# A change to a kernel

A Trainium2 kernel in raw Bass. Each change is traced through the code before it is run; then its result is given, and at the end why.

## The inputs

From the reference program:

~~~python
kernel_name = 'mk_flamingo_gated_d2_seqx_r8_5a30d8'
~~~

The reference program's inputs, by name, type and shape:

~~~text
x: float32 [4, 256, 256]
ctx_2048: float32 [4, 256, 256]
g_xattn: float32 [2]
g_ffn: float32 [2]
L0_xattn_Wq: float32 [256, 256]
L0_xattn_bq: float32 [256]
L0_xattn_Wkv: float32 [256, 512]
L0_xattn_bkv: float32 [512]
L0_xattn_Wp: float32 [256, 256]
L0_xattn_bp: float32 [256]
L0_ffn_router_weight: float32 [32, 256]
L0_ffn_e_bias: float32 [32]
L0_ffn_Wg: float32 [32, 176, 256]
L0_ffn_Wu: float32 [32, 176, 256]
L0_ffn_Wd: float32 [32, 256, 176]
L0_ffn_sWg: float32 [352, 256]
L0_ffn_sWu: float32 [352, 256]
L0_ffn_sWd: float32 [256, 352]
L1_ffn_gate_w: float32 [256, 32]
L1_ffn_wg: float32 [32, 256, 96]
L1_ffn_wu: float32 [32, 256, 96]
L1_ffn_wd: float32 [32, 96, 256]
L1_ffn_sg: float32 [256, 192]
L1_ffn_su: float32 [256, 192]
L1_ffn_sd: float32 [192, 256]
~~~

## The kernel

This version passes the check below. Parts that the changes do not touch are left out, as marked.

~~~python
from contextlib import ExitStack
import concourse.bass as bass
from concourse import mybir
F32 = mybir.dt.float32
F16 = mybir.dt.float16
BF16 = mybir.dt.bfloat16
I32 = mybir.dt.int32
U32 = mybir.dt.uint32
ALU = mybir.AluOpType
ACT = mybir.ActivationFunctionType
AX = mybir.AxisListType
P = 128
T = 1024
NT = T // P
D = 256
KD = D // P
BANK = 512
NH = T // BANK
HEADS0, HD0 = 16, 16
Q_PARTS = (0, 0, 0, 1, 1, 1, 2, 2)
K_PARTS = (0, 1, 2, 0, 1, 2, 0, 1)
PAIRS = len(Q_PARTS)
assert PAIRS * HD0 == P and set(zip(Q_PARTS, K_PARTS)) == {(i, j) for i in range(3) for j in range(3)} - {(2, 2)}
K_SLOTS = 5
ROUND = 1.5 * 2.0 ** 23
# ... lines 26 to 28 left out
TH = NT // 2
HT = T // 2
# ... lines 31 to 38 left out
EXPERTS = 32
ROWS = P // EXPERTS
GROUPS, GTOP = 8, 4
TOP = (8, 6)
BLOCKS = tuple((T * k + EXPERTS * (P - 1)) // P for k in TOP)
# ... lines 44 to 50 left out
        self.engine, self.done, self.count = engine, done, 0
# ... lines 52 to 55 left out
def build(nc, a):
    ctx = ExitStack()
    with ctx:
        def sb(name, shape, dt=F32, stack=ctx):
            return stack.enter_context(nc.sbuf_tensor(name, shape, dt))
        def sem(name):
            return ctx.enter_context(nc.semaphore(name))
        psum = ctx.enter_context(nc.psum_tensor("psum", [P, 8, BANK], F32))
        def bank(b, n=1):
            return psum[:, b:b + n, :].rearrange("p b n -> p (b n)")
        def bank16(b, dt):
            return bank(b).bitcast(dt)
        x = sb("x", [P, NT, D])
        xaug = sb("xaug", [P, NT, ROW])
        xn = xaug[:, :, 0:D]
        ctok = sb("ctok", [P, NT, D])
        ctxT = sb("ctxT", [P, KD, T])
        xT = sb("xT", [P, KD, T])
# ... lines 74 to 76 left out
        bp_b = sb("bp_b", [P, D])
        eb_b = sb("eb_b", [P, EXPERTS])
        gates = sb("gates", [P, 4])
        tgate = sb("tgate", [P, 4])
        ident = sb("ident", [P, P])
        ident16 = sb("ident16", [P, P], F16)
        identb = sb("identb", [P, P], BF16)
# ... lines 84 to 111 left out
        mask = sb("mask", [P, NT, EXPERTS])
# ... lines 113 to 125 left out
        low = sb("low", [P, BLOCKS[0]])
# ... lines 127 to 129 left out
        both = sb("both", [P, IDX, 2, EXPERTS])
# ... lines 131 to 138 left out
        before = sb("before", [P, P])
# ... lines 140 to 143 left out
        y_dram = [nc.dram_tensor(f"y_dram{i}", (T * TOP[i] + Y_RING * P, D), F32, kind="Internal").ap() for i in range(2)]
        attention0 = ExitStack()
        kstack = sb("kstack", [P, HEADS0, T], BF16, attention0)
        qstack = sb("qstack", [P, 2, HEADS0, HT], BF16, attention0)
        kflat = kstack[:, :, :].rearrange("p a n -> p (a n)")
        qflat = qstack[:, :, :, :].rearrange("p f a n -> p (f a n)")
        at = {"k": 0, "q": 0}
# ... lines 151 to 154 left out
        wkv_raw = in_stack("k", KD * 2 * D, F32).rearrange("p (k n) -> p k n", k=KD)
        wq_raw = in_stack("k", KD * D, F32).rearrange("p (k n) -> p k n", k=KD)
        vT = in_stack("q", KD * T, F32).rearrange("p (k t) -> p k t", k=KD)
        viT = in_stack("q", KD * T, BF16).rearrange("p (k t) -> p k t", k=KD)
        k_rows = in_stack("q", NT * HEADS0 * K_SLOTS * HD0, BF16).rearrange("p (x r d) -> p x r d", r=K_SLOTS, d=HD0)
        assert max(at.values()) <= HEADS0 * T
        with ExitStack() as prep:
            bq_b = sb("bq_b", [P, D], F32, prep)
            bk_b = sb("bk_b", [P, D], F32, prep)
# ... lines 164 to 166 left out
            amax = sb("amax", [P, NT * HEADS0], F32, prep)
            step_of = sb("step_of", [P, NT * HEADS0], F32, prep)
            inv = sb("inv", [P, NT * HEADS0], F32, prep)
# ... lines 170 to 173 left out
        pT = sb("pT", [P, PT_RING, NT, P], F16, attention0)
        q_rows = sb("q_rows", [P, NT * HEADS0, PAIRS, HD0], BF16, attention0)
        attention0.close()
# ... lines 177 to 182 stand in the diff
        sg = sb("sg", [P, 2, 176])
        h = sb("h", [P, 2, 176])
        hT = sb("hT", [P, 2, D])
# ... lines 186 to 191 left out
        a1nb = sb("a1nb", [P, A1_RING, 4])
        a1sum = sb("a1sum", [P, A1_RING, 4])
        a1rs = sb("a1rs", [P, A1_RING, 4])
# ... lines 195 to 201 stand in the diff
                last = dve.bn_stats(stats[:, i, :], x[:, i, :])
            step(last)
            for i in range(t, t + n):
                last = dve.bn_aggr(mv[:, i, :], stats[:, i, :])
            last.then_inc(done, 1)
        def norm_rstd(pool, step, t, turn, stats_ready, done, spread=1.0, n=2):
            at = slice(t, t + n)
            pool.wait_ge(stats_ready, turn + 1)
            pool.tensor_scalar(shift[:, at], mv[:, at, 0], -1.0, None, ALU.mult)
            step(pool.tensor_scalar(rstd[:, at], mv[:, at, 1], spread, spread * EPS, ALU.mult, ALU.add))
            step(pool.tensor_tensor(rstd[:, at], rstd[:, at], half[:, at], ALU.pow))
            pool.tensor_tensor(shift[:, at], shift[:, at], rstd[:, at], ALU.mult).then_inc(done, 1)
        def norm_apply(act, t, turn, rstd_ready, done, n=2):
            act.wait_ge(rstd_ready, turn + 1)
            for i in range(t, t + n):
                act.activation(xn[:, i, :], x[:, i, :], ACT.Identity, bias=shift[:, i:i + 1],
                               scale=rstd[:, i:i + 1]).then_inc(done, 1)
        c1 = {n: sem("c1_" + n) for n in (
# ... lines 220 to 227 stand in the diff
        by_head = "p t (h d) -> p (t h) d"
        tokh = tok[:, :, :].rearrange(by_head, h=HEADS0)
# ... lines 230 to 246 stand in the diff
            def _(sp):
                for k in range(KD):
                    sp.dma_start(ctxT[:, k, :], a["ctxT"][k * P:(k + 1) * P, :]).then_inc(ld["ctxT"], 16)
                sp.dma_start(x[:, :, :], a["x"].rearrange("(n p) d -> p n d", p=P)).then_inc(ld["x"], 16)
                sp.dma_start(wq_raw, a["Wq"].rearrange("(k p) n -> p k n", p=P)).then_inc(ld["wq"], 16)
                sp.dma_start(bk_b[:, :], a["bk"].partition_broadcast(P)).then_inc(ld["b"], 16)
                sp.dma_start(bv_c[:, :], a["bv"]).then_inc(ld["b"], 16)
                sp.dma_start(bq_b[:, :], a["bq"].partition_broadcast(P)).then_inc(ld["b"], 16)
                sp.dma_start(bp_b[:, :], a["bp"].partition_broadcast(P)).then_inc(ld["b"], 16)
                sp.dma_start(eb_b[:, :], a["e_bias"].partition_broadcast(P)).then_inc(ld["b"], 16)
                sp.dma_start(gates[:, 0:2], a["g_xattn"].partition_broadcast(P)).then_inc(ld["g"], 16)
                sp.dma_start(gates[:, 2:4], a["g_ffn"].partition_broadcast(P)).then_inc(ld["g"], 16)
                sp.dma_start(ctok[:, :, :], a["ctx"].rearrange("(n p) d -> p n d", p=P)).then_inc(ld["ctok"], 16)
                sp.dma_start(wp[:, :, :], a["Wp"].rearrange("(k p) n -> p k n", p=P)).then_inc(ld["wp"], 16)
                sp.dma_start(rw[:, :, :, :], a["rw"].rearrange("l (k p) n -> p l k n", p=P)).then_inc(ld["rw"], 16)
                sp.wait_ge(c1["zeros"], 1)
                for layer in range(2):
                    sp.dma_start(xs_dram[layer].rearrange("(e s) n -> s e n", s=SEG)[0:P],
                                 zeros[:, :].unsqueeze(1).to_broadcast([P, EXPERTS, ROW])).then_inc(padded[layer], 16)
            @block.gpsimd
            def _(pool):
# ... lines 268 to 272 left out
                                        base=0, pattern=[[-1, P]], channel_multiplier=1))
                pool.tensor_copy(ident16[:, :], ident[:, :]).then_inc(c1["ident"], 1)
                pool.tensor_copy(identb[:, :], ident[:, :]).then_inc(c1["ident"], 1)
# ... lines 276 to 289 stand in the diff
                pool.iota(row_no[:, :], pattern=[[0, 1]], base=0, channel_multiplier=1, **small)
                pool.iota(expert_no[:, :], pattern=[[1, EXPERTS]], base=0, channel_multiplier=0, **small)
                pool.iota(expert_row[:, :], pattern=[[SEG, EXPERTS]], base=0, channel_multiplier=0, **small)
# ... lines 293 to 301 left out
            def _(act):
                act.dma_start(wkv_raw, a["Wkv"].rearrange("(k p) n -> p k n", p=P)).then_inc(ld["wkv"], 16)
                act.wait_ge(c1["ident"], 1)
                act.activation(warm[:, :], half[:, :], ACT.Copy)
                def v_out(u):
                    c, n = divmod(u, NH)
                    act.wait_ge(c1["v_ps"], u + 1)
                    act.activation(vT[:, c, n * BANK:(n + 1) * BANK], bank(2 + u % 2), ACT.Identity,
                                   bias=bv_c[:, c:c + 1]).then_inc(c1["v_sb"], 1)
                norm_apply(act, 0, 0, c1["rstd"], c1["xn"])
                norm_apply(act, 2, 1, c1["rstd"], c1["xn"])
                act.wait_ge(ld["b"], 80)
# ... lines 314 to 319 stand in the diff
                for n in range(NH):
                    for k in range(KD):
# ... lines 322 to 329 stand in the diff
                act.activation(k_rows[:, :, 1, :], tokh2, ACT.Copy).then_inc(c1["mid"], 1)
                def stacks(first, last):
                    for i in range(first, last):
                        if STACK_ON_ACT[i]:
                            act.wait_ge(c1["st_ps"], i + 1)
                            stack_out(lambda o, p_: act.activation(o, p_, ACT.Copy), i).then_inc(c1["st_a"], 1)
# ... lines 336 to 345 stand in the diff
                dve.wait_ge(ld["x"], 16)
                for u in range(NT // 2):
                    norm_stats(dve, step, 2 * u, c1["stats"])
                dve.wait_ge(ld["b"], 80)
# ... lines 350 to 356 stand in the diff
                    step(dve.tensor_reduce(amax[:, :], tokh, AX.X, ALU.max, apply_absolute_value=True))
                    if scale != 1.0:
                        step(dve.tensor_scalar(amax[:, :], amax[:, :], scale, None, ALU.mult))
                    step(dve.tensor_scalar(step_of[:, :], amax[:, :], 1.0 / QMAX, SMIN, ALU.mult, ALU.max))
                    step(dve.reciprocal(inv[:, :], step_of[:, :]))
                    if scale != 1.0:
                        step(dve.tensor_scalar(inv[:, :], inv[:, :], scale, None, ALU.mult))
                    step(dve.tensor_tensor(tokh2, tokh, over_dims(inv[:, :]), ALU.mult))
# ... lines 365 to 373 stand in the diff
                def lowest(rows, mid, low, turn):
# ... lines 375 to 384 stand in the diff
                step(dve.tensor_reduce(vmax[:, :], vT, AX.X, ALU.max, apply_absolute_value=True))
# ... lines 386 to 398 stand in the diff
                        if not STACK_ON_ACT[i]:
# ... lines 400 to 440 stand in the diff
                        if u >= 2:
                            pe.wait_ge(c1["v_sb"], u - 1)
                        cols = slice(D + c * P, D + (c + 1) * P)
                        for k in range(KD):
                            last = pe.matmul(bank(2 + u % 2), wkv_raw[:, k, cols], ctxT[:, k, n * BANK:(n + 1) * BANK],
# ... lines 446 to 451 stand in the diff
                        u = n * KD + k
                        for j in range(BANK // P):
                            last = pe.transpose(bank(4 + u)[:, j * P:(j + 1) * P],
                                                xn[:, n * (BANK // P) + j, k * P:(k + 1) * P], ident[:, :])
                        last.then_inc(c1["x_ps"], 1)
                def stack(i):
                    if i >= 4:
                        pe.wait_ge(*stack_copied(i - 4))
                    into = bank16(4 + i % 4, BF16)
                    if i < HEADS0:
                        flat = k_rows.rearrange("p (t h) r d -> p t h (r d)", h=HEADS0)
                        for t in range(NT):
                            at_ = slice(t * P, (t + 1) * P)
                            for side in range(2):
# ... lines 466 to 482 stand in the diff
                        last = pe.transpose(bank16(2 + c, BF16)[:, t * P:(t + 1) * P],
                                            viT[:, c, t * P:(t + 1) * P], identb[:, :])
                    last.then_inc(c1["vt_ps"], 1)
                for i in range(8, HEADS0):
                    stack(i)
                pe.wait_ge(c1["v16"], KD)
                pe.wait_ge(c1["rows"], 2)
                for i in range(HEADS0, STACKS):
                    stack(i)
        UNITS, TILES = (176, 96), (44, 24)
        PART_ROWS, PARTS = (88, 96), (2, 1)
        SHARED = (3, 2)
# ... lines 495 to 501 stand in the diff
            for t in range(NT):
                units += [(layer, "shared", t, part) for part in range(SHARED[layer])]
            units += [(layer, "routed", b, 0) for b in range(BLOCKS[layer])]
        FIRST = (0, NT * SHARED[0] + BLOCKS[0])
        LAST = (FIRST[1], len(units))
# ... lines 507 to 514 left out
        def ends(q):
            layer, kind, _, part = units[q]
# ... lines 517 to 530 left out
        UNIT = [slice(2 * u, 2 * u + 2) for u in range(NT // 2)]
# ... lines 532 to 545 left out
        c2 = {n: sem("c2_" + n) for n in ("max", "scores", "exp", "p16", "out_ps", "rden", "osb", "q_ps", "q")}
        pT_in = [sem(f"c2_pT_in{i}") for i in range(PT_RING)]
# ... lines 548 to 554 stand in the diff
        gu0 = [sem(f"cw_gu0_{i}") for i in range(2)]
        xs_in = [sem(f"xs_in{i}") for i in range(XS_RING)]
# ... lines 557 to 559 left out
        cf = {n: sem("cf_" + n) for n in (
            "xT_ps", "xT_sb", "g_ps", "s", "h", "hT_ps", "hT_sb", "down", "y_ps", "y_sb", "x_sh", "idx", "half", "pe_sum", "sum")}
# ... lines 562 to 576 left out
        with nc.Block() as block:
            @block.sync
            def _(sp):
                def turn(s):
                    sp.wait_ge(c2["p16"], s + 1)
                    if s >= PT_RING:
                        sp.wait_ge(c2["out_ps"], s - PT_RING + 1)
                    sp.dma_start_transpose(pT[:, s % PT_RING, :, :], p16[:, s % P_RING, :]).then_inc(pT_in[s % PT_RING], 16)
                def tiles_in(layer, first, n, done):
                    src = wffn[layer][SHARED[layer] + first:SHARED[layer] + first + n, :, 0:2 * D]
                    at = slice(first * 2 * D, (first + n) * 2 * D)
                    sp.dma_start(W[:, at].rearrange("p (j n) -> p j n", j=n), src.rearrange("j p n -> p j n")).then_inc(done, 16)
                def shared_in(layer):
                    n = SHARED[layer]
                    sp.dma_start(sw[:, 0:n, :], wffn[layer][0:n].rearrange("j p n -> p j n")).then_inc(cw["shared"], 16)
                def table_of(layer, b):
                    n = min(IDX, BLOCKS[layer] - b)
                    _, rows = nc.values_load_multi_w_load_instructions(
# ... lines 595 to 600 left out
                def block_in(layer, b, row, expert):
                    slot = b % XS_RING
# ... lines 603 to 605 left out
                    sp.dma_start(xs[:, slot, :], xs_dram[layer][bass.DynSlice(row, P), :]).then_inc(xs_in[slot], 16)
                    if layer == 0:
                        if b >= XS_RING:
                            sp.wait_ge(cf["down"], unit_of_block(b - XS_RING) + 1)
                        rows = wffn[0][SHARED[0]:, :, 2 * D:].rearrange("j (e c s) n -> j e c s n", e=EXPERTS, s=2)
                        for half in range(2):
                            sp.dma_start(dn[slot][half * TILES[0]:(half + 1) * TILES[0], :, :],
                                         rows[:, bass.DynSlice(expert, 1), :, half, :].rearrange("j e c n -> j (e c) n")
                                         ).then_inc(dn_in[slot], 16)
# ... lines 615 to 622 left out
                def sums_in(layer, t):
# ... lines 624 to 626 left out
                    src = y_dram[layer][t * P * k:(t + 1) * P * k, :].rearrange("(p k) d -> p (k d)", k=k)
                    sp.dma_start(rows_of(layer, t)[:, 0:k * D], src).then_inc(y_in[t], 16)
                def layer_out(layer):
                    for slot in range(Y_RING):
                        sp.wait_ge(y_out[slot], all_scattered(layer, slot))
# ... lines 632 to 649 stand in the diff
                blocks_in(0)
                layer_out(0)
                for t in range(NT):
                    sums_in(0, t)
                shared_in(1)
                for first in range(0, TILES[1], 4):
                    tiles_in(1, first, 4, cw["gu1"])
                sp.wait_ge(cx["pT_ps"], 2 * PAIRS1)
                sp.wait_ge(cf["sum"], NT)
                down1 = wffn[1][SHARED[1]:, :, 2 * D:].rearrange("j (e r) n -> j r e n", r=ROWS)
                for r in range(ROWS):
                    sp.dma_start(dn1[r * TILES[1]:(r + 1) * TILES[1], :, :], down1[:, r, :, :]).then_inc(cw["down1"], 16)
# ... lines 662 to 666 left out
                for u in range(NT // 2):
                    sp.wait_ge(cf["sum"], NT + 2 * u + 2)
                    sp.dma_start(o[:, UNIT[u], :], x[:, UNIT[u], :]).then_inc(stored, 16)
                sp.wait_ge(stored, 16 * (NT // 2))
            @block.tensor
# ... lines 672 to 679 stand in the diff
                        last = pe.matmul(bank(s_bank(s) + n), qstack[:, t // TH, head, t % TH * P:(t % TH + 1) * P],
                                         kstack[:, head, n * BANK:(n + 1) * BANK], start=True, stop=True)
                    last.then_inc(c2["scores"], 1)
                def attend(s):
                    t, head = step_at(s)
                    if head == 0 and t >= 1:
                        pe.wait_ge(c2["osb"], t)
                    pe.wait_ge(*pT_landed(s))
                    out = bank(0)[:, head * HD0:(head + 1) * HD0]
                    for k in range(NT):
                        v = v16[:, k, head * HD0:(head + 1) * HD0]
                        pe.matmul(out, pT[:, s % PT_RING, k, :], v, start=k == 0, stop=False)
                        last = pe.matmul(out, unlift[:, :], v, start=False, stop=k == NT - 1)
# ... lines 693 to 705 stand in the diff
                        pe.wait_ge(cp["ranked"], u)
                    ps = bank(post_bank(0, u))
                    for k in range(KD):
                        for i in range(2):
                            last = pe.transpose(ps[:, k * D + i * P:k * D + (i + 1) * P],
                                                osb[:, (2 * u + i) % TH, k * P:(k + 1) * P], ident[:, :])
                    last.then_inc(cp["o_ps"], 1)
                def project(u):
                    pe.wait_ge(cp["o_sb"], u + 1)
                    ps = bank(post_bank(0, u))
# ... lines 716 to 719 left out
                    last.then_inc(cp["y_ps"], 1)
                def x_transposed(layer, u):
                    pe.wait_ge(cn[2 * layer]["xn"], 2 * u + 2)
                    if layer == 1:
                        pe.wait_ge(cp["ranked"], turn_no(1, u) - 1)
                    ps = bank(post_bank(layer, u))
# ... lines 726 to 729 left out
                    last.then_inc(cp["x_ps"], 1)
                def route(layer, u):
                    pe.wait_ge(cp["x_sb"], turn_no(layer, u))
                    ps = bank(post_bank(layer, u))
# ... lines 734 to 737 left out
                    last.then_inc(cp["route_ps"], 1)
                def rank(layer, u):
                    pe.wait_ge(cp["mask"], turn_no(layer, u))
                    first, second = mask[:, 2 * u, :], mask[:, 2 * u + 1, :]
                    one, two, total = [bank(post_bank(layer, u))[:, i * EXPERTS:(i + 1) * EXPERTS] for i in range(3)]
# ... lines 743 to 746 left out
                    pe.matmul(total, ones[:, :], second, start=False, stop=True).then_inc(cp["rank_ps"], 1)
# ... lines 748 to 755 left out
                def x_block_transposed(q):
                    layer, _, b, _ = units[q]
                    n = block_no(q)
                    slot = b % XS_RING
                    pe.wait_ge(xs_in[slot], 16 * ring_turn(layer, b, XS_RING))
# ... lines 761 to 764 left out
                    ps = bank((7, 0)[n % 2])
# ... lines 766 to 774 left out
                def gate_up(q):
                    layer, kind, index, part = units[q]
                    if q >= 2:
                        pe.wait_ge(cf["h"], q - 1)
# ... lines 779 to 785 stand in the diff
                                             start=k == 0, stop=k == KD - 1)
# ... lines 787 to 794 stand in the diff
                        pe.wait_ge(cf["xT_sb"], n + 1)
                        for k in range(KD):
# ... lines 797 to 800 left out
                def h_transposed(q):
# ... lines 802 to 804 left out
                    _, rows, parts = unit_shape(q)
# ... lines 806 to 808 left out
                def down(q):
                    layer, kind, index, part = units[q]
# ... lines 811 to 814 left out
                    _, rows, parts = unit_shape(q)
                    out = bank(5 + i % 2)[:, 0:D]
                    if kind == "routed" and layer == 0:
                        pe.wait_ge(dn_in[index % XS_RING], 32 * (index // XS_RING + 1))
# ... lines 819 to 828 left out
                def ffn(layer, i):
                    first, end = FIRST[layer], LAST[layer]
# ... lines 831 to 841 left out
                def scores1(n):
                    t = n // 2
                    pe.wait_ge(ld["ctok"], 16)
                    pe.wait_ge(cn[1]["xn"], t + 1)
                    if n >= 2:
                        pe.wait_ge(cx["exp"], n - 1)
                    for m in range(2):
                        for u in range(2):
                            at = (n % 2 * 2 + u) * HD1
                            rows = slice(at, at + HD1)
# ... lines 852 to 946 left out
            def _(act):
                def exp(s):
                    t, head = step_at(s)
# ... lines 950 to 964 left out
                def route_out(layer, u):
                    act.wait_ge(cp["route_ps"], turn_no(layer, u))
                    act.wait_ge(cp["placed"], turn_no(layer, u) - 1)
                    act.activation(score[:, :, :], bank(post_bank(layer, u))[:, 0:2 * EXPERTS].rearrange("p (t e) -> p t e", t=2),
                                   ACT.Tanh, scale=0.5).then_inc(cp["route_sb"], 1)
# ... lines 970 to 991 left out
                def ffn(layer, i):
                    first, end = FIRST[layer], LAST[layer]
# ... lines 994 to 1012 left out
                def inverse_out1(t):
                    act.wait_ge(cx["out_ps"], t + 1)
                    act.activation(inv1[:, :], bank(0)[:, D:2 * D], ACT.Copy, scale=tgate[:, 1:2]).then_inc(cx["inv"], 1)
# ... lines 1016 to 1064 left out
            def _(dve):
                step = Chain(dve, chain["dve"])
                def row_max(s):
                    dve.wait_ge(c2["scores"], s + 1)
                    if s >= S_RING:
                        dve.wait_ge(c2["exp"], s - S_RING + 1)
                    dve.tensor_reduce(nmax[:, s % S_RING:s % S_RING + 1], bank(s_bank(s), 2), AX.X,
                                      ALU.max, negate=True).then_inc(c2["max"], 1)
                def inverse_sum(t):
                    dve.wait_ge(c2["exp"], (t + 1) * HEADS0)
                    dve.reciprocal(rden[:, t, :], esum[:, t, :]).then_inc(c2["rden"], 1)
                def heads(v):
                    return v.rearrange("p (h d) -> p h d", h=HEADS0)
                def tile_out(t):
                    dve.wait_ge(c2["out_ps"], (t + 1) * HEADS0)
                    dve.wait_ge(c2["rden"], t + 1)
                    dve.tensor_tensor(heads(osb[:, t % TH, :]), heads(bank(0)[:, 0:D]),
# ... lines 1082 to 1089 stand in the diff
                    dve.wait_ge(cp["x"], u + 1)
                    norm_stats(dve, step, 2 * u, cn[0]["stats"])
                def over_tokens(v, n):
                    return v.unsqueeze(1).to_broadcast([P, n, EXPERTS])
# ... lines 1094 to 1101 left out
                def choose0(part, u):
                    sc, sf, ch = score[:, :, :], sfc[:, :, :], chosen[:, :, :]
                    if part == 0:
                        dve.wait_ge(cp["route_sb"], turn_no(0, u))
# ... lines 1106 to 1127 left out
                    elif part == 5:
                        pick_marked(chosen, top8, sfc, 2)
                        dve.tensor_tensor(mask[:, UNIT[u], :], sf, ch, ALU.not_equal).then_inc(cp["mask"], 1)
                def choose1(u):
                    dve.wait_ge(cp["route_sb"], turn_no(1, u))
# ... lines 1133 to 1138 left out
                    dve.tensor_tensor(mask[:, UNIT[u], :], mout[:, :, 0:EXPERTS], sc, ALU.not_equal).then_inc(cp["mask"], 1)
                def place(part, layer, u):
# ... lines 1141 to 1143 left out
                    if part == 0:
                        dve.wait_ge(cp["mask"], turn_no(layer, u))
# ... lines 1146 to 1159 left out
                    elif part == 2:
                        dve.wait_ge(cp["rank_ps"], turn_no(layer, u))
                        ps = bank(post_bank(layer, u))
                        step(dve.scalar_tensor_tensor(pos[:, :, :], ps[:, 0:2 * EXPERTS].rearrange("p (t e) -> p t e", t=2), 1.0,
                                                      over_tokens(base[:, u % 2, :], 2), ALU.add, ALU.add))
                        dve.tensor_tensor(base[:, 1 - u % 2, :], base[:, u % 2, :], ps[:, 2 * EXPERTS:3 * EXPERTS],
                                          ALU.add).then_inc(cp["ranked"], 1)
                        step(dve.tensor_tensor(pos[:, :, :], pos[:, :, :], mask[:, here, :], ALU.mult))
                    else:
                        pick_first(pos, posf, 2)
                        dve.tensor_scalar(posi[:, here, 0:k], posf[:, :, 0:k], 1.0, None, ALU.subtract).then_inc(cp["placed"], 1)
                def tables(part, layer):
                    nb = BLOCKS[layer]
                    if part == 0:
                        dve.wait_ge(cp["ranked"], turn_no(layer, 3))
# ... lines 1175 to 1179 left out
                        before_it, own_count, nth, latest, rows = [bv[:, i:i + 1] for i in range(5)]
# ... lines 1181 to 1196 left out
                        dve.tensor_copy(rep[:, :, :], bv[:, 8:12].unsqueeze(2).to_broadcast([P, 4, P])).then_inc(cp["rep"], 1)
                    else:
                        dve.wait_ge(cp["rep_ps"], layer + 1)
                        ps = bank(7)
# ... lines 1201 to 1207 left out
                        dve.scalar_tensor_tensor(filled[:, 0:nb], ps[:, 2 * P:2 * P + nb], row_no[:, :], low[:, 0:nb],
                                                 ALU.is_gt, ALU.mult).then_inc(cp["tab"], 1)
                        dve.wait_ge(cp["tab"], layer + 1)
                def hidden(q):
# ... lines 1212 to 1218 left out
                    if routed(q):
                        by_tile = "p (j r) -> p j r"
                        dve.tensor_tensor(to.rearrange("p (r j) -> p j r", r=ROWS), s_.rearrange(by_tile, r=ROWS),
                                          u_.rearrange(by_tile, r=ROWS), ALU.mult).then_inc(cf["h"], 1)
                    else:
                        dve.tensor_tensor(to, s_, u_, ALU.mult).then_inc(cf["h"], 1)
                def hidden_turned(q):
                    _, rows, parts = unit_shape(q)
# ... lines 1227 to 1229 left out
                    dve.tensor_copy(hT[0:rows, q % 2, 0:parts * P], bank(4)[0:rows, 0:parts * P]).then_inc(cf["hT_sb"], 1)
                def goes_to(layer, b, part):
                    n = min(IDX, BLOCKS[layer] - b)
                    blocks, slots = slice(b, b + n), slice(b % XS_RING, b % XS_RING + n)
# ... lines 1234 to 1242 left out
                    else:
# ... lines 1244 to 1251 left out
                        dve.tensor_copy(idxi[:, slots], idxf[:, blocks]).then_inc(cf["idx"], n)
                def shared_out(q):
                    layer, _, t, _ = units[q]
                    dve.wait_ge(cf["down"], q + 1)
                    dve.scalar_tensor_tensor(x[:, t, :], bank(5 + item(q) % 2)[:, 0:D], tgate[:, 2 + layer:3 + layer], x[:, t, :],
                                             ALU.mult, ALU.add).then_inc(cf["x_sh"], 1)
                def ffn(layer, i):
                    first, end = FIRST[layer], LAST[layer]
# ... lines 1260 to 1275 left out
                def routed_sum(layer, t):
# ... lines 1277 to 1279 left out
                    if layer == 1 and pooled(layer, t):
                        dve.wait_ge(cf["pe_sum"], SUMMED_ON_PE.index(t) + 1)
                        dve.tensor_tensor(x[:, t, :], x[:, t, :], bank(2 + SUMMED_ON_PE.index(t))[:, 0:D],
                                          ALU.add).then_inc(cf["sum"], 1)
# ... lines 1284 to 1294 left out
                    dve.tensor_tensor(x[:, t, :], x[:, t, :], acc[:, t % 2, :], ALU.add).then_inc(cf["sum"], 1)
# ... lines 1296 to 1315 left out
                def tile_out1(t):
                    dve.wait_ge(cx["inv"], t + 1)
                    dve.tensor_tensor(out1[:, :], bank(0)[:, 0:D], inv1[:, :], ALU.mult).then_inc(cx["out"], 1)
                    dve.wait_ge(cx["out"], t + 1)
                    dve.tensor_tensor(x[:, t, :], x[:, t, :], out1[:, :], ALU.add).then_inc(cx["x"], 1)
                    if t % 2 == 1:
                        dve.wait_ge(cx["x"], t + 1)
# ... lines 1323 to 1334 stand in the diff
                    elif t and at == 6:
                        tile_out(t - 1)
                    w, at = divmod(s, 2 * HEADS0)
# ... lines 1338 to 1398 left out
            def _(pool):
                step = Chain(pool, chain["pool"])
                def quantize(s):
                    pool.wait_ge(c2["exp"], s + 1)
                    if s >= P_RING:
                        pool.wait_ge(*pT_landed(s - P_RING))
                    pool.tensor_scalar(p16[:, s % P_RING, :], e[:, s % 2, :], PMAX, LIFT, ALU.mult,
                                       ALU.add).then_inc(c2["p16"], 1)
                def scatter(layer, i):
# ... lines 1408 to 1412 left out
                    if i % per == 0:
                        pool.wait_ge(cp["placed"], turn_no(layer, u))
                        pool.wait_ge(cn[2 * layer]["xn"], 2 * u + 2)
# ... lines 1416 to 1418 left out
                def y_scatter(layer, b):
# ... lines 1420 to 1422 left out
                    slot = b % XS_RING
                    pool.indirect_dma_start(
                        y_dram[layer][:, :], bass.IndirectOffsetOnAxis(idxi[:, slot:slot + 1], 0), ybuf[:, b % Y_RING, :],
                        None).then_inc(y_out[b % Y_RING], 16)
                def half_sum(layer, t):
# ... lines 1428 to 1430 left out
                    step(pool.tensor_tensor(y[:, 0:n], y[:, 0:n], y[:, n:2 * n], ALU.add))
                    n //= 2
                    pool.tensor_tensor(y[:, 0:n], y[:, 0:n], y[:, n:2 * n], ALU.add).then_inc(cf["half"], 1)
# ... lines 1434 to 1443 stand in the diff
                    if s >= 61 and s % 2 == 1:
                        scatter(0, sent)
# ... lines 1446 to 1482 left out
def _expert_tiles(gate, up, down, s_gate, s_up, s_down):
# ... lines 1484 to 1488 left out
    rows = down.reshape(e_, j, ROWS, d).transpose(1, 0, 2, 3).reshape(j * P, d)
# ... lines 1490 to 1527 left out
~~~

## The check

Each version is built for the chip and then run in the instruction-level simulator with its race detector on. The run must end, and the outputs must be finite and agree with the reference within bounds. A version can fail by a data race, a semaphore race, a deadlock, NaN or inf, wrong values, a read of memory that it has not written, or a refusal by the build. The simulator fills memory that was never written with NaN and refuses most reads of bytes that still belong to an earlier tile.

## Change 1, to the kernel above

~~~diff
--- before.py
+++ after.py
@@ -177,6 +177,7 @@
         W = sb("W", [P, 44 * 2 * D])
         dn = [v[0:88, i * 2 * D:(i + 1) * 2 * D].rearrange("p (c n) -> p c n", c=2)
               for v in (oT[:, :, :].rearrange("p k t -> p (k t)"), osb_v[:, :]) for i in range(XS_RING // 2)]
+        sw = sb("sw", [P, 3, 3 * D])
         xs = sb("xs", [P, XS_RING, ROW])
         ybuf = sb("ybuf", [P, Y_RING, D])
         xTs = sb("xTs", [P, 2, KD, P])
@@ -195,7 +196,6 @@
         inv1 = sb("inv1", [P, D])
         out1 = sb("out1", [P, D])
         rep = sb("rep", [P, 4, P])
-        sw = sb("sw", [P, 3, 3 * D])
         ld = {n: sem("ld_" + n) for n in ("x", "ctxT", "ctok", "wkv", "wq", "wp", "rw", "b", "g")}
         def norm_stats(dve, step, t, done, n=2):
             for i in range(t, t + n):
@@ -220,8 +220,9 @@
             "dve", "pool", "ident", "stats", "rstd", "xn", "k_ps", "k_sb", "v_ps", "v_sb", "x_ps", "x_sb", "q_ps", "q_sb",
             "hat", "high", "rest", "mid", "low", "rows", "st_ps", "st_a", "st_d", "v_inv", "vi", "gate", "vt_ps", "v16", "zeros")}
         padded = [sem(f"padded{i}") for i in range(2)]
+        K_BANKS, Q_BANKS = (0, 1, 4, 5), (0, 1, 2, 3)
         STACKS = HEADS0 + 2
-        STACK_ON_ACT = [i not in (8, 9, 10, 13, 14, 16) for i in range(STACKS)]
+        STACK_ON_ACT = [i not in (8, 9, 15, 16) for i in range(STACKS)]
         def stack_copied(i):
             mine = STACK_ON_ACT[i]
             return c1["st_a" if mine else "st_d"], sum(1 for v in STACK_ON_ACT[:i + 1] if v == mine)
@@ -230,17 +231,17 @@
         tokh2 = tok2[:, :, :].rearrange(by_head, h=HEADS0)
         def over_dims(v):
             return v.unsqueeze(2).to_broadcast([P, NT * HEADS0, HD0])
-        def q_turned(t, hh):
-            return qstack[:, t // TH, hh * 8:(hh + 1) * 8, t % TH * P:(t % TH + 1) * P]
+        def q_turned(t, first, n):
+            return qstack[:, t // TH, first:first + n, t % TH * P:(t % TH + 1) * P]
         def stack_out(copy, i):
             ps = bank16(4 + i % 4, BF16)
             if i < HEADS0:
                 return copy(kstack[:, i, :], ps)
-            return copy(q_turned(0, i - HEADS0), ps.rearrange("p (h n) -> p h n", h=8))
-        def q_tile_turned(pe, ps, t, hh):
-            for i in range(8):
+            return copy(q_turned(0, (i - HEADS0) * 8, 8), ps.rearrange("p (h n) -> p h n", h=8))
+        def q_tile_turned(pe, ps, t, first, n):
+            for i in range(n):
                 last = pe.transpose(ps[:, i * P:(i + 1) * P],
-                                    q_rows[:, t * HEADS0 + hh * 8 + i, :, :].rearrange("p r d -> p (r d)"), identb[:, :])
+                                    q_rows[:, t * HEADS0 + first + i, :, :].rearrange("p r d -> p (r d)"), identb[:, :])
             return last
         with nc.Block() as block:
             @block.sync
@@ -276,14 +277,18 @@
                 pool.memset(unlift[:, :], -LIFT)
                 for u in range(NT // 2):
                     norm_rstd(pool, step, 2 * u, u, c1["stats"], c1["rstd"])
+                pool.wait_ge(ld["b"], 80)
+                pool.wait_ge(c1["gate"], 1)
+                step(pool.tensor_scalar(bp_b[:, :], bp_b[:, :], tgate[:, 0:1], None, ALU.mult))
+                for t in range(NT):
+                    pool.wait_ge(c1["xn"], t + 1)
+                    pool.tensor_tensor(x[:, t, :], x[:, t, :], bp_b[:, :], ALU.add)
                 pool.wait_ge(c1["v_inv"], 1)
                 for c in range(KD):
                     last = pool.tensor_scalar(vT[:, c, :], vT[:, c, :], vinv[:, c:c + 1], ROUND, ALU.mult, ALU.add)
                 step(last)
-                pool.tensor_scalar(viT, vT, ROUND, None, ALU.subtract).then_inc(c1["vi"], 1)
-                pool.wait_ge(ld["b"], 80)
-                pool.wait_ge(c1["gate"], 1)
-                step(pool.tensor_scalar(bp_b[:, :], bp_b[:, :], tgate[:, 0:1], None, ALU.mult))
+                for c in range(KD):
+                    pool.tensor_scalar(viT[:, c, :], vT[:, c, :], 1.0, -ROUND, ALU.mult, ALU.add).then_inc(c1["vi"], 1)
                 pool.memset(ones[:, :], 1.0)
                 pool.memset(restart[:, :, :], 1.0)
                 small = {"allow_small_or_imprecise_dtypes": True}
@@ -314,6 +319,8 @@
                 v_out(0)
                 norm_apply(act, 4, 2, c1["rstd"], c1["xn"])
                 v_out(1)
+                act.wait_ge(ld["g"], 32)
+                act.activation(tgate[:, :], gates[:, :], ACT.Tanh).then_inc(c1["gate"], 1)
                 norm_apply(act, 6, 3, c1["rstd"], c1["xn"])
                 v_out(2)
                 v_out(3)
@@ -322,8 +329,6 @@
                         u = n * KD + k
                         act.wait_ge(c1["x_ps"], u + 1)
                         act.activation(xT[:, k, n * BANK:(n + 1) * BANK], bank(4 + u), ACT.Copy).then_inc(c1["x_sb"], 1)
-                act.wait_ge(ld["g"], 32)
-                act.activation(tgate[:, :], gates[:, :], ACT.Tanh).then_inc(c1["gate"], 1)
                 act.wait_ge(c1["hat"], 1)
                 act.activation(k_rows[:, :, 0, :], tokh, ACT.Copy).then_inc(c1["high"], 1)
                 act.wait_ge(c1["rest"], 1)
@@ -336,10 +341,10 @@
                 stacks(0, 8)
                 act.wait_ge(c1["hat"], 2)
                 act.activation(q_rows[:, :, 0, :], tokh, ACT.Copy).then_inc(c1["high"], 1)
-                stacks(8, 13)
+                stacks(8, 12)
                 act.wait_ge(c1["rest"], 2)
                 act.activation(q_rows[:, :, 3, :], tokh2, ACT.Copy).then_inc(c1["mid"], 1)
-                stacks(13, STACKS)
+                stacks(12, STACKS)
             @block.vector
             def _(dve):
                 step = Chain(dve, c1["dve"])
@@ -350,7 +355,7 @@
                 def evacuate(u, banks, ps, sb_, bias_b):
                     dve.wait_ge(ps, u + 1)
                     dve.tensor_tensor(tok[:, 2 * u:2 * u + 2, :],
-                                      bank(u % banks).rearrange("p (t n) -> p t n", t=2),
+                                      bank(banks[u]).rearrange("p (t n) -> p t n", t=2),
                                       bias_b[:, :].unsqueeze(1).to_broadcast([P, 2, D]),
                                       ALU.add).then_inc(sb_, 1)
                 def quantize(scale):
@@ -365,9 +370,9 @@
                     step(dve.tensor_scalar(tokh2, tokh2, ROUND, ROUND, ALU.add, ALU.subtract))
                     dve.tensor_tensor(tokh, tokh2, over_dims(step_of[:, :]), ALU.mult).then_inc(c1["hat"], 1)
                 def repeat(rows, slots, src, part=slice(0, NT * HEADS0)):
-                    for slot in slots:
-                        last = dve.tensor_copy(rows[:, part, slot, :], rows[:, part, src, :])
-                    return last
+                    n, m = part.stop - part.start, len(slots)
+                    return dve.tensor_copy(rows[:, part, slots.start:slots.stop, :],
+                                           rows[:, part, src:src + 1, :].to_broadcast([P, n, m, HD0]))
                 def rest(rows, turn):
                     dve.wait_ge(c1["high"], turn)
                     dve.tensor_tensor(tokh2, tokh, rows[:, :, 0, :], ALU.subtract).then_inc(c1["rest"], 1)
@@ -375,10 +380,8 @@
                     dve.wait_ge(c1["mid"], turn)
                     dve.tensor_tensor(rows[:, :, low, :], tokh2, rows[:, :, mid, :],
                                       ALU.subtract).then_inc(c1["low"], 1)
-                for u in range(2):
-                    evacuate(u, 2, c1["k_ps"], c1["k_sb"], bk_b)
-                for u in range(2, NT // 2):
-                    evacuate(u, 2, c1["k_ps"], c1["k_sb"], bk_b)
+                for u in range(NT // 2):
+                    evacuate(u, K_BANKS, c1["k_ps"], c1["k_sb"], bk_b)
                 dve.wait_ge(c1["k_sb"], NT // 2)
                 quantize(1.0)
                 dve.wait_ge(c1["v_sb"], KD * NH)
@@ -386,13 +389,11 @@
                 rest(k_rows, 1)
                 step(dve.tensor_scalar(sv[:, :], vmax[:, :], 1.0 / QMAX, SMIN, ALU.mult, ALU.max))
                 dve.reciprocal(vinv[:, :], sv[:, :]).then_inc(c1["v_inv"], 1)
-                repeat(k_rows, (3,), 0)
+                for u in range(NT // 2):
+                    evacuate(u, Q_BANKS, c1["q_ps"], c1["q_sb"], bq_b)
                 lowest(k_rows, 1, 2, 1)
-                repeat(k_rows, (4,), 1).then_inc(c1["rows"], 1)
-                dve.wait_ge(c1["rows"], 1)
-                dve.wait_ge(c1["low"], 1)
-                for u in range(NT // 2):
-                    evacuate(u, NT // 2, c1["q_ps"], c1["q_sb"], bq_b)
+                repeat(k_rows, range(3, 4), 0)
+                repeat(k_rows, range(4, 5), 1).then_inc(c1["rows"], 1)
                 dve.wait_ge(c1["q_sb"], NT // 2)
                 def stacks(first, last):
                     for i in range(first, last):
@@ -400,41 +401,39 @@
                             dve.wait_ge(c1["st_ps"], i + 1)
                             stack_out(dve.tensor_copy, i).then_inc(c1["st_d"], 1)
                 quantize(HD0 ** -0.5)
-                stacks(0, 11)
+                stacks(0, 10)
                 rest(q_rows, 2)
+                first, others = slice(0, HEADS0), slice(HEADS0, NT * HEADS0)
+                repeat(q_rows, range(1, 3), 0, first)
                 for c in range(KD):
                     dve.wait_ge(c1["vt_ps"], c + 1)
                     dve.tensor_copy(v16[:, :, c * P:(c + 1) * P],
                                     bank16(2 + c, BF16).rearrange("p (t n) -> p t n", t=NT)).then_inc(c1["v16"], 1)
-                stacks(11, 15)
+                lowest(q_rows, 3, 6, 2)
+                repeat(q_rows, range(4, 6), 3, first)
+                dve.wait_ge(c1["low"], 2)
+                repeat(q_rows, range(7, 8), 6, first).then_inc(c1["rows"], 1)
+                stacks(10, 16)
                 dve.tensor_scalar(out_scale[:, :], sv[:, :], 1.0 / PMAX, None, ALU.mult)
-                lowest(q_rows, 3, 6, 2)
-                first, others = slice(0, HEADS0), slice(HEADS0, NT * HEADS0)
-                repeat(q_rows, (1, 2), 0, first)
-                repeat(q_rows, (4, 5), 3, first)
-                dve.wait_ge(c1["low"], 2)
-                repeat(q_rows, (7,), 6, first).then_inc(c1["rows"], 1)
-                repeat(q_rows, (1, 2), 0, others)
-                stacks(15, STACKS)
-                repeat(q_rows, (4, 5), 3, others)
-                repeat(q_rows, (7,), 6, others)
+                repeat(q_rows, range(1, 3), 0, others)
+                stacks(16, STACKS)
+                repeat(q_rows, range(4, 6), 3, others)
+                repeat(q_rows, range(7, 8), 6, others)
             @block.tensor
             def _(pe):
-                def project_tokens(act_T, w, ps, banks, sb_, turned=None):
+                def project_tokens(act_T, w, ps, banks, turned=None):
                     for u in range(NT // 2):
-                        if u >= banks:
-                            pe.wait_ge(sb_, u - banks + 1)
                         if turned is not None and u % 2 == 0:
                             pe.wait_ge(turned, KD * (u // 2 + 1))
                         for j in range(2):
                             tt = slice((2 * u + j) * P, (2 * u + j + 1) * P)
                             for k in range(KD):
-                                last = pe.matmul(bank(u % banks)[:, j * D:(j + 1) * D], act_T[:, k, tt], w[:, k, 0:D],
+                                last = pe.matmul(bank(banks[u])[:, j * D:(j + 1) * D], act_T[:, k, tt], w[:, k, 0:D],
                                                  start=k == 0, stop=k == KD - 1)
                         last.then_inc(ps, 1)
                 pe.wait_ge(ld["wkv"], 16)
                 pe.wait_ge(ld["ctxT"], 32)
-                project_tokens(ctxT, wkv_raw, c1["k_ps"], 2, c1["k_sb"])
+                project_tokens(ctxT, wkv_raw, c1["k_ps"], K_BANKS)
                 for c in range(KD):
                     for n in range(NH):
                         u = c * NH + n
@@ -446,6 +445,7 @@
                                              start=k == 0, stop=k == KD - 1)
                         last.then_inc(c1["v_ps"], 1)
                 pe.wait_ge(c1["ident"], 2)
+                pe.wait_ge(c1["k_sb"], NT // 2)
                 for n in range(NH):
                     pe.wait_ge(c1["xn"], NT // NH * (n + 1))
                     for k in range(KD):
@@ -466,17 +466,16 @@
                                 last = pe.transpose(into[side * P // 2:(side + 1) * P // 2, at_],
                                                     flat[:, t, i, side * HD0:side * HD0 + P // 2], identb[:, :])
                     else:
-                        last = q_tile_turned(pe, into, 0, i - HEADS0)
+                        last = q_tile_turned(pe, into, 0, (i - HEADS0) * 8, 8)
                     last.then_inc(c1["st_ps"], 1)
                 pe.wait_ge(ld["wq"], 16)
-                pe.wait_ge(c1["k_sb"], NT // 2)
                 pe.wait_ge(c1["v_sb"], KD * NH)
-                project_tokens(xT, wq_raw, c1["q_ps"], NT // 2, c1["q_sb"], c1["x_sb"])
+                project_tokens(xT, wq_raw, c1["q_ps"], Q_BANKS, c1["x_sb"])
                 pe.wait_ge(c1["rows"], 1)
                 pe.wait_ge(c1["low"], 1)
                 for i in range(8):
                     stack(i)
-                pe.wait_ge(c1["vi"], 1)
+                pe.wait_ge(c1["vi"], KD)
                 pe.wait_ge(c1["q_sb"], NT // 2)
                 for c in range(KD):
                     for t in range(NT):
@@ -495,7 +494,9 @@
         SUMMED_ON_PE = (1, 4, 7)
         GATE_SCALE = (2.5, 1.0)
         STEPS = HEADS0 * NT
-        TURN_AT = (2, 6, 10, 14, 18, 22, 26, 30, 34, 36, 62, 64, 66, 68)
+        SHARED_AT, SHARED_AFTER = (48, 52, 56), 8
+        W_AT = range(70, 102, 4)
+        TURN_AT = [HEADS0 * t + at for t in range(NT - 1) for at in (2, 5, 8, 11)]
         wffn = (a["wffn0"], a["wffn1"])
         units = []
         for layer in range(2):
@@ -548,7 +549,7 @@
         cn = [{n: sem(f"cn{i}_" + n) for n in ("stats", "rstd", "xn")} for i in range(3)]
         chain = {n: sem("chain_" + n) for n in ("dve", "pool")}
         cp = {n: sem("cp_" + n) for n in (
-            "bp", "o_ps", "o_sb", "y_ps", "x", "x_ps", "x_sb", "route_ps", "route_sb", "mask", "rank_ps", "ranked", "placed",
+            "o_ps", "o_sb", "y_ps", "x", "x_ps", "x_sb", "route_ps", "route_sb", "mask", "rank_ps", "ranked", "placed",
             "rep", "rep_ps", "tab")}
         scattered = [sem(f"scattered{i}") for i in range(2)]
         cw = {n: sem("cw_" + n) for n in ("shared", "gu1", "down1")}
@@ -632,18 +633,18 @@
                 loaded = 0
                 for s in range(STEPS):
                     turn(s)
-                    if s == TURN_AT[-1] + 8:
-                        sp.wait_ge(c2["q_ps"], len(TURN_AT))
-                        shared_in(0)
-                    if s in (70, 86):
+                    if s in SHARED_AT:
+                        sp.wait_ge(c2["q_ps"], SHARED_AFTER)
+                        part = SHARED_AT.index(s)
+                        sp.dma_start(sw[:, part, :], wffn[0][part]).then_inc(cw["shared"], 16)
+                    if s in W_AT:
                         sp.wait_ge(c2["scores"], STEPS // 2)
-                        tiles_in(0, 16 + (s - 70) // 4, 4, gu0[loaded % 2])
-                        loaded += 1
+                        tiles_in(0, 16 + W_AT.index(s), 1, gu0[0])
                 sp.wait_ge(c2["scores"], STEPS)
                 for first in (0, 4, 8, 12, 24, 28, 32, 36, 40):
                     if first == 32:
                         sp.wait_ge(c2["out_ps"], STEPS)
-                    sp.wait_ge(gu0[loaded % 2], 16 * (loaded // 2))
+                    sp.wait_ge(gu0[loaded % 2], 16 * ((loaded % 2 == 0) * len(W_AT) + loaded // 2))
                     tiles_in(0, first, 4, gu0[loaded % 2])
                     loaded += 1
                 sp.wait_ge(cp["y_ps"], NT // 2)
@@ -672,8 +673,8 @@
             def _(pe):
                 def scores(s):
                     t, head = step_at(s)
-                    if t and head % 8 == 0:
-                        pe.wait_ge(c2["q"], 2 * t - 1 + head // 8)
+                    if t and head % 4 == 0:
+                        pe.wait_ge(c2["q"], 4 * t - 3 + head // 4)
                     if s >= S_RING:
                         pe.wait_ge(c2["exp"], s - S_RING + 1)
                     for n in range(NH):
@@ -693,13 +694,9 @@
                     last.then_inc(c2["out_ps"], 1)
                 def q_transposed(j):
                     pe.wait_ge(c2["q"], j)
-                    if TURN_AT[j] > 4 * HEADS0 - 4:
-                        pe.wait_ge(cp["ranked"], 1)
-                    q_tile_turned(pe, bank16(1, BF16), 1 + j // 2, j % 2).then_inc(c2["q_ps"], 1)
+                    q_tile_turned(pe, bank16(0, BF16)[:, BANK:2 * BANK], 1 + j // 4, j % 4 * 4, 4).then_inc(c2["q_ps"], 1)
                 def o_transposed(u):
                     pe.wait_ge(c2["osb"], 2 * u + 2)
-                    if u < 2:
-                        pe.wait_ge(c2["q"], (10, 14)[u])
                     if u == NT // 2 - 1:
                         pe.wait_ge(c2["exp"], STEPS)
                     elif u > 0:
@@ -779,7 +776,7 @@
                     n_units, _, _ = unit_shape(q)
                     out = bank(2 + q % 2)[:, 0:2 * n_units]
                     if kind == "shared":
-                        pe.wait_ge(cw["shared"], 16 * (layer + 1))
+                        pe.wait_ge(cw["shared"], 16 * (SHARED[0] + layer))
                         pe.wait_ge(cp["x_sb"], turn_no(layer, index // 2))
                         for k in range(KD):
                             last = pe.matmul(out, xT[:, k, tile_cols(index)], sw[:, part, k * D:(k + 1) * D],
@@ -787,8 +784,8 @@
                     else:
                         n = block_no(q)
                         if index == 0 and layer == 0:
-                            pe.wait_ge(gu0[0], 16 * 6)
-                            pe.wait_ge(gu0[1], 16 * 5)
+                            pe.wait_ge(gu0[0], 16 * (len(W_AT) + 5))
+                            pe.wait_ge(gu0[1], 16 * 4)
                         elif index == 0:
                             pe.wait_ge(cw["gu1"], 16 * 6)
                             pe.wait_ge(cw["down1"], 16 * ROWS)
@@ -1082,8 +1079,6 @@
                                       rden[:, t, :].unsqueeze(2).to_broadcast([P, HEADS0, HD0]), ALU.mult).then_inc(c2["osb"], 1)
                 def post_x(u):
                     two = slice(2 * u, 2 * u + 2)
-                    if u == 0:
-                        dve.wait_ge(cp["bp"], NT // 2)
                     dve.wait_ge(cp["y_ps"], u + 1)
                     dve.scalar_tensor_tensor(x[:, two, :], bank(post_bank(0, u)).rearrange("p (t n) -> p t n", t=2), tgate[:, 0:1],
                                              x[:, two, :], ALU.mult, ALU.add).then_inc(cp["x"], 1)
@@ -1323,12 +1318,12 @@
                         norm_stats(dve, step, t - 1, cn[2]["stats"])
                 def q_out(j):
                     dve.wait_ge(c2["q_ps"], j + 1)
-                    dve.tensor_copy(q_turned(1 + j // 2, j % 2),
-                                    bank16(1, BF16).rearrange("p (h n) -> p h n", h=8)).then_inc(c2["q"], 1)
+                    dve.tensor_copy(q_turned(1 + j // 4, j % 4 * 4, 4),
+                                    bank16(0, BF16)[:, BANK:2 * BANK].rearrange("p (h n) -> p h n", h=4)).then_inc(c2["q"], 1)
                 for s in range(STEPS):
                     row_max(s)
-                    if s - 1 in TURN_AT:
-                        q_out(TURN_AT.index(s - 1))
+                    if s - 3 in TURN_AT:
+                        q_out(TURN_AT.index(s - 3))
                     t, at = divmod(s, HEADS0)
                     if t and at == 2:
                         inverse_sum(t - 1)
@@ -1434,10 +1429,6 @@
                 sent = 0
                 for s in range(STEPS):
                     quantize(s)
-                    if s in (4, 8, 12, 16):
-                        two = x[:, UNIT[s // 4 - 1], :]
-                        pool.tensor_tensor(two, two, bp_b[:, :].unsqueeze(1).to_broadcast([P, 2, D]),
-                                           ALU.add).then_inc(cp["bp"], 1)
                     w, at = divmod(s, 2 * HEADS0)
                     if 1 <= w <= 3 and at == 9:
                         norm_rstd(pool, step, 2 * w - 2, w - 1, cn[0]["stats"], cn[0]["rstd"])
~~~

### Trace

1. The hunks, in order.
- `sw` moves from the last SBUF allocation to directly after `W`.
- `K_BANKS` (0,1,4,5), `Q_BANKS` (0..3); DVE now copies stacks 8, 9, 15, 16.
- `q_turned` and `q_tile_turned` take a first head and a count.
- Pool: the `bp_b` scale moves ahead of the `v_inv` wait and `x += bp_b` moves into block 1; `viT` is written per `c`, `vi` counts to 2.
- ACT: the `tgate` Tanh moves earlier; the stack split moves to 12.
- DVE: `repeat` becomes one broadcast copy; the evacuations and the q-row sequence are reordered.
- PE: the bank-reuse wait goes; the `k_sb` wait moves before the x transposes; `vi` is waited to KD.
- SP: `sw` loads in three parts at s=48,52,56; W tiles 16..23 load singly on `gu0[0]`.
- Block 2: q turns become 28 turns of 4 heads in the upper half of bank 0; `cp["bp"]` is removed.

2. Counts. `gu0[0]` receives 8 single loads, then `loaded` = 0,2,4,6,8: 13 loads, matching `16 * (len(W_AT) + 5)`. `gu0[1]` receives 1,3,5,7: 4 loads, matching `16 * 4`. The SP waits on `gu0[0]` are 128, 144, 160, ..., each the total issued so far. `cw["shared"]` reaches 48 after layer 0 and 64 after `shared_in(1)`, matching `16 * (3 + layer)`. `scores` for t=1, head 0 waits q>=1 and for t=7, head 12 waits 28 = `len(TURN_AT)`. Turn j=4(t-1)+i is copied at s=16(t-1)+(5,8,11,14), before step 16t. The counts agree.

3. Block 1 banks. K writes banks 0,1,4,5 once each, so no reuse wait is needed. The x transposes into 4..7 now follow `pe.wait_ge(c1["k_sb"], NT // 2)`. Q into 0,1 follows that wait, and into 2,3 follows `v_sb`>=4. Stacks into 4..7 follow the `turned` wait x_sb>=4. These are closed.

4. Pool's `x += bp_b`. ACT's read of `x[:, t]` is ordered by `c1["xn"]`>=t+1, and DVE's stats precede it through stats, rstd, xn. The `bp_b` write is closed by `step`. Deadlock? Pool waits `gate` after all four `norm_rstd`. ACT issues Tanh after `norm_apply(act, 4, ...)` and `v_out(1)`, neither of which depends on later Pool work. `norm_apply(6)` needs rstd>=4, already issued. No cycle. The new `viT` form, `vT*1.0 - ROUND`, gives the same values.

5. DVE reorder: does the Q evacuation overwrite `tok` while it is still read? The K readers are ACT's `high` copy (waited in `rest`) and `rest` itself. The `step` after `rest` waits on a later DVE completion, so both finish before `evacuate`. The Q `quantize` overwrites `tok2`, which `lowest` reads. The removed waits `rows`>=1 and `low`>=1 covered that. Now the first `step` in `quantize` (the `amax` reduce) is issued after `lowest` and waited on before `tokh2` is written, and ACT's mid copy was waited inside `lowest`. Closed by that step. `repeat(k_rows, range(4, 5), 1)` follows the `mid` wait; `repeat(q_rows, range(7, 8), 6)` follows `low`>=2.

6. Block 1 stack order. `stack_copied`: ACT has 0..7, 10..14, 17; DVE has 8, 9, 15, 16. PE's order is stacks 0-7, vT transposes, stacks 8-15, then 16, 17. DVE copies 8 and 9 (needing `vi`, which needs `v_inv`, issued earlier), then `rest(q_rows, 2)` needs `high`>=2, which ACT gives before `stacks(8, 12)`. ACT copies 10, 11, waits `rest`>=2, gives `mid`, copies 12-14. DVE `lowest` gets `mid`, raises `rows` to 2, copies 15, then 16. PE stack 16 waits copy 12 and `rows`>=2. No cycle forms. Stack 16 overwrites `qstack`, which aliases `vT`, `viT`, `k_rows`; the waits `v16`>=2 and `rows`>=2 are retained.

7. `sw` aliasing. `attention0.close()` frees the region, so later tensors overlay it. `kstack` takes 16·1024·2 = 32768 B and `qstack` 32768 B (16384 per half). `pT` takes PT_RING·2048 B and `q_rows` 128·256 = 32768 B. `W` takes 44·512·4 = 90112 B. Tiles 16-23 are bytes 32768-49152, the first `qstack` half, loaded after `scores`>=64; this confirms a common base. `sw` is bytes 90112-99328.
Lines 170-173 are left out, so the start of `q_rows` is not exact. The `out_ps`>=STEPS wait before tile 32 (byte 65536) guards what lies there. `q_rows` starts at 65536 plus `pT` plus unseen tensors. With PT_RING around 4 and `e`/`p16` nearby, `sw` either overlaps `pT` or other live buffers, or covers an early part of `q_rows`. The wait `q_ps`>=8 frees rows of tiles 0..2, the first 12288 B of `q_rows`. `sw` (9216 B) fits there if `q_rows` starts between 87040 and 90112. The old code already waited on `q_ps` before the load. This cannot be settled from the printed lines.

8. Bank 0 in block 2. `attend(s)` writes `bank(0)[:, head*16...]`, fp32 columns 0..255. `q_transposed` now writes bf16 columns 512..1023 of bank 0, fp32 columns 256..511. `q_out(j)` reads that half on DVE at DVE step TURN_AT+3. The Trainium skill, "PSUM — Partial Sum Buffer", states that a TensorE write and a VectorE read in one bank and quadrant collide even on disjoint columns.
Is `attend` held off while `q_out` reads? Its waits are `c2["osb"]` at head 0 only and `pT_landed(s)`. Take j=0: DVE does `row_max(5)`, then `q_out(0)`. An `attend(s')` needs `pT_landed(s')`, which follows p16, exp and `row_max(s')`. For s'<=5 those `row_max` precede `q_out(0)` on DVE, so that chain does not place the copy before those attends. For it to come after them, `q_ps` or `scores(5)` must follow them in PE order. PE issues `scores` ahead of `attend` by the pipeline lag, so some attends with s'<=5 come after both `scores(5)` and the transpose at step 2. No `c2["q"]` wait appears in `attend`. `scores` waits on q only for the previous tile's turns, and `q_transposed(1)` waits q>=1 at about step 5, which orders only what PE issues after it. The PE main loop is left out; with the transpose at step 2 and the next at step 5, the attends issued between them write bank 0 unordered against `q_out(0)` whenever they follow `scores(5)` or precede its increment without DVE being held.
More closely: `row_max(s+3)` waits `scores`>=s+4. If PE issues `scores(s+3)` right before `q_transposed(j+1)`, the attends of earlier steps are complete and later ones are held by the q wait. The spacing of 3 fits that design for at=2,5,8. For at=11 the copy comes at DVE step 14, and the next `q_transposed` is at step 18; the next q wait is in `scores(16t)`, q>=4t-3, which asks only for that tile's first turn. Attends issued at PE steps 11 to 14 are then unordered with `q_out(3)`.

9. The reverse pair: `tile_out(t-1)` reads bank 0 at DVE at=6 while transposes at at=5 and 8 write it. The transpose at at=8 waits q from DVE at=8, after `tile_out`. The one at at=5 waits the copy at at=5, and `tile_out` at at=6 waits only `out_ps` and `rden`; whether `scores`/`out_ps` follow it in PE order is unseen.
A bf16 transpose clears the bank's written-bits, but each attend group is contiguous on PE, so sums are unaffected.

10. Weighing. Counts and block 1 close. `sw` placement is undecided. The shared bank 0 leaves, on the printed waits, at least the fourth turn's DVE read unordered against `attend` writes in the same bank. The bytes are disjoint, so the version passes if the detector goes by address; by bank it is a race, met first near step 14. The forecast is a PSUM bank conflict.

Verdict before the run: it fails with a data race (chance of passing: 36 in 100).

### Result

The version failed with a data race.

~~~text
PsumBankConflict: PSUM bank conflict (core 0): PE WRITE(psum) and the earlier DVE READ(psum) both use PSUM bank 0, partitions 0-31, and nothing orders them: the earlier instruction is DVE instruction #67 and engine PE is only synchronized with DVE instructions through #65.
Prior Instruction I-19609 : DVE TensorCopy wait:S[c2_q_ps]>=1 out=[dt.bfloat16@qstack_set+128:[[16384, 128], [512, 4], [1, 128]]] in=[dt.bfloat16@psum_set+512:[[8192, 128], [1, 512]]]  update:S[c2_q]++1
Current Instruction I-6147 :  PE Matmult wait:S[c2_pT_in0]>=16 out=[dt.float32@psum_set:[[4096, 128], [1, 16]]] in=[dt.float16@osb_v_set+2048:[[4096, 128], [1, 16]], dt.float16@pT_set:[[4096, 128], [1, 128]]] start_tensor_calc=True stop_tensor_calc=False tile_size=(128, 128) tile_position=(0, 0) 
Prior Instruction Traceback:
  File 
~~~

## Trying a fix

Step 8 found it: DVE #67 is `q_out(0)` reading bank 0, the PE `Matmult` behind `pT_in0` is `attend(0)`, and PE knows DVE only through #65. Every `attend` after a `q_transposed(j)` must wait for that turn's copy; `attend` is the common place.

~~~diff
--- before.py
+++ after.py
@@ -682,6 +682,9 @@
                                          kstack[:, head, n * BANK:(n + 1) * BANK], start=True, stop=True)
                     last.then_inc(c2["scores"], 1)
+                turned = []
                 def attend(s):
                     t, head = step_at(s)
+                    if turned:
+                        pe.wait_ge(c2["q"], turned.pop() + 1)
                     if head == 0 and t >= 1:
                         pe.wait_ge(c2["osb"], t)
@@ -696,4 +699,5 @@
                     pe.wait_ge(c2["q"], j)
                     q_tile_turned(pe, bank16(0, BF16)[:, BANK:2 * BANK], 1 + j // 4, j % 4 * 4, 4).then_inc(c2["q_ps"], 1)
+                    turned.append(j)
                 def o_transposed(u):
                     pe.wait_ge(c2["osb"], 2 * u + 2)
~~~

The first attend after each turn waits for its copy, and PE order covers later ones, including the fourth turn of a tile. The new risk is a deadlock: the copy follows `row_max(TURN_AT[j] + 3)` and other DVE work whose PE producers may stand after that attend in the left-out loop. `tile_out` against a turn's transpose, and the place of `sw`, also rest on unseen lines. Chance of passing: 57 in 100.

The patched version passed the check.

The pass confirms that ordering each `attend` behind the copy of the turns before it closes the bank conflict without a deadlock; the patched version was not run on a chip. The patch cures the fault and keeps all 28 turns in bank 0. It gives up the overlap of a turn's copy with the following `attend`. The forecast left open `tile_out` against a turn's transpose and the place of `sw`; both rest on left-out lines, and the check reported neither.

## Why change 1 failed

The rule, from the message and from the Trainium skill, "PSUM — Partial Sum Buffer": two engines in one bank and quadrant must be ordered, even on disjoint columns. That page gives a `PSUM_COLLISION` error, status 1004, and mostly wrong data for the colliding reader, here the DVE copy in `q_out`, which writes what it read into `qstack`. A chip is harmed whenever the two overlap (not run).

Before the change `q_out` read bank 1, apart from the bank 0 that `attend` writes, so `attend` needed no wait on `c2["q"]`.

The trace in hindsight. Step 8 decided it: shared bank 0, and no `c2["q"]` wait in `attend`; it even opened on j=0. Step 10 is false in "met first near step 14": the first conflict reported is `q_out(0)`, copied at s=5, against `attend(0)`. That followed from step 8's guess "The spacing of 3 fits that design for at=2,5,8", which the message refutes for at=2. The guess rested on the left-out PE loop, as did step 9. The message settles that the check goes by bank and quadrant, not address. Step 7's doubt closes in the simulator: the patched version keeps `sw` after `W` and `SHARED_AFTER` at 8, and passes. Step 9's `tile_out` pair still shares bank 0 there, and the check reports no conflict.

To carry over. When a raw Bass change moves a PSUM staging area into the unused columns of a bank that another engine is using, check every access of that bank and quadrant by one engine against every access of it by another engine (PE, DVE or ACT, reads included) for a semaphore order, starting with the first trip. Disjoint columns do not separate them.
